# A change to a kernel

A Trainium2 kernel in raw Bass. Each change is traced through the code before it is run; then its result is given, and at the end why.

## The inputs

The reference program's inputs, by name, type and shape:

~~~text
x: float32 [3125, 128]
src: int32 [103125]
dst: int32 [103125]
edge_attr_32: float32 [103125, 32]
L0_gnn_Wq: float32 [256, 128]
L0_gnn_bq: float32 [256]
L0_gnn_Wk: float32 [256, 128]
L0_gnn_bk: float32 [256]
L0_gnn_Wv: float32 [256, 128]
L0_gnn_bv: float32 [256]
L0_gnn_We: float32 [256, 32]
L0_gnn_Wskip: float32 [128, 128]
L0_gnn_bskip: float32 [128]
L0_gnn_ln1_g: float32 [128]
L0_gnn_ln1_b: float32 [128]
L0_gnn_W1: float32 [256, 128]
L0_gnn_b1: float32 [256]
L0_gnn_W2: float32 [128, 256]
L0_gnn_b2: float32 [128]
L0_gnn_ln2_g: float32 [128]
L0_gnn_ln2_b: float32 [128]
L1_gnn_W0: float32 [128, 256]
L1_gnn_as0: float32 [4, 64]
L1_gnn_ad0: float32 [4, 64]
L1_gnn_b0: float32 [256]
L1_gnn_W1: float32 [256, 256]
L1_gnn_as1: float32 [4, 64]
L1_gnn_ad1: float32 [4, 64]
L1_gnn_b1: float32 [256]
L1_gnn_W2: float32 [256, 128]
L1_gnn_as2: float32 [4, 32]
L1_gnn_ad2: float32 [4, 32]
L1_gnn_b2: float32 [128]
L2_gnn_base_w_src: float32 [128, 128]
L2_gnn_spline_w_src: float32 [128, 128, 11]
L2_gnn_base_w_dst: float32 [128, 128]
L2_gnn_spline_w_dst: float32 [128, 128, 11]
L2_gnn_double_attn: float32 [1, 4, 32]
L2_gnn_bias: float32 [128]
L2_gnn_prelu_a: float32 []
L3_gnn_Wq: float32 [4, 128, 32]
L3_gnn_Wk: float32 [4, 128, 32]
L3_gnn_Wv: float32 [4, 128, 32]
~~~

## The kernel

This version passes the check below. Parts that the changes do not touch are left out, as marked.

~~~python
from contextlib import ExitStack
import numpy as np
import concourse.bass as bass
from concourse import mybir
F32 = mybir.dt.float32
I32 = mybir.dt.int32
ALU = mybir.AluOpType
ACT = mybir.ActivationFunctionType
X = mybir.AxisListType.X
P = 128
N = 3125
E = 103125
# ... lines 13 to 21 left out
G = 5
NG = NB // G
# ... lines 24 to 31 left out
S = CT // U
assert RT % CT == 0 and CT % U == 0 and U == 3
assert RT % UC == 0 and NB % G == 0 and RT % U == 0
class Ctx:
    def __init__(self, nc):
        self.nc = nc
        self.keep = ExitStack()
        self.gather_sems = {n: self.keep.enter_context(nc.semaphore(n)) for n in
                            ["dsts_in", "marked"] + [f"got{b}" for b in range(UC)] + [f"gathered{b}" for b in range(U)]}
    def sb(self, name, shape, dt=F32, stack=None):
        return (stack or self.keep).enter_context(self.nc.sbuf_tensor(name, shape, dt))
    def dram(self, name, shape, dt=F32):
        return self.nc.dram_tensor(name, shape, dt, kind="Internal").ap()
class Phase:
    def __init__(self, c, name):
        self.c, self.nc, self.name = c, c.nc, name
        self.stack = ExitStack()
        self.sems = {}
    def sem(self, name):
        if name in self.c.gather_sems:
            self.sems[name] = self.c.gather_sems[name]
        if name not in self.sems:
            self.sems[name] = self.stack.enter_context(self.nc.semaphore(f"{self.name}_{name}"))
        return self.sems[name]
    def sb(self, name, shape, dt=F32):
        return self.stack.enter_context(self.nc.sbuf_tensor(f"{self.name}_{name}", shape, dt))
    def ps(self, name, shape, dt=F32):
        return self.stack.enter_context(self.nc.psum_tensor(f"{self.name}_{name}", shape, dt))
    def close(self):
        used = [s for n, s in self.sems.items() if n in self.c.gather_sems]
        if used:
            self.nc.gpsimd.dma_reset(range(min(x.num for x in used), max(x.num for x in used) + 1))
        for sem in self.sems.values():
            self.nc.gpsimd.sem_clear(sem)
        self.nc.all_engine_barrier()
        self.stack.close()
class Chain:
    def __init__(self, eng, sem, steps=None):
        self.eng, self.sem, self.steps, self.k, self.base, self.first = eng, sem, steps, 0, 0, steps is None
        self.fixed = steps is not None
    def begin(self, i):
        if self.fixed:
            assert self.k in (0, self.steps), self.k
            self.base = i * self.steps
        elif isinstance(i, int):
            self.base, self.first = 0, True
        else:
            if self.first:
                self.steps = self.k
            self.base, self.first = i * self.steps, False
        self.k = 0
    def link(self, ins):
        self.k += 1
        ins.then_inc(self.sem, 1)
        self.eng.wait_ge(self.sem, self.base + self.k)
def loop(eng, n, body):
    body(0)
    if n > 1:
# ... lines 90 to 100 stand in the diff
    i_col = ph.sb("i_col", [P, NB], I32)
    i_256 = ph.sb("i_256", [P, 2 * P], I32)
# ... lines 103 to 108 left out
    before = ph.sb("before", [P, NB])
# ... lines 110 to 136 left out
    both = ph.sb("both", [RT, 2, P])
# ... lines 138 to 150 left out
    d_pen = c.dram("d_pen", [4, RT, P])
    stage = ph.sb("stage", [P, UC, 1], I32)
# ... lines 153 to 158 stand in the diff
    with nc.Block() as block:
        @block.gpsimd
        def _(g):
# ... lines 162 to 164 left out
            g.memset(T.ident[:], 0.0).then_inc(s("blank"), 1)
            g.memset(upper[:], 1.0).then_inc(s("blank"), 1)
            g.wait_ge(s("blank"), 2)
            g.affine_select(out=T.ident[:], in_=T.ident[:], compare_op=ALU.not_equal, fill=1.0, base=0,
# ... lines 169 to 172 left out
            for b in range(NB):
                g.indirect_dma_start(out=dsts[:, b, :], out_offset=None, in_=dst_rows[:, :],
# ... lines 175 to 182 left out
            def chunks(i):
                for b in range(UC):
                    reuse(g, s(f"diff{b}"), i)
                    reuse(g, s(f"kept{b}"), i)
                    g.wait_ge(s(f"stage_ready{b}"), i + 1)
                    g.nop(nofuse=True)
                    g.indirect_dma_start(out=got[:, b, :], out_offset=None, in_=chunk_ix[:, :],
                                         in_offset=bass.IndirectOffsetOnAxis(ap=stage[:, b, :], axis=0)
                                         ).then_inc(s(f"got{b}"), 16)
            loop(g, RT // UC, chunks)
        @block.sync
        def _(sp):
# ... lines 195 to 200 stand in the diff
            sp.dma_start(T.xs[0:N - (NB - 1) * P, NB - 1, :], x_in[(NB - 1) * P:N, :]).then_inc(s("x_in"), 16)
            sp.wait_ge(s("zeros"), 1)
# ... lines 203 to 210 left out
            sp.wait_ge(s("x_in"), 32)
# ... lines 212 to 222 left out
                             ).then_inc(s("pen_in"), 16)
            sp.wait_ge(s("pen_in"), 64)
# ... lines 225 to 230 stand in the diff
            pe.matmul(pt[0:NB, 1, 0:1], upper[:], last_rp[:], start=True, stop=True).then_inc(s("carry_ps"), 1)
# ... lines 232 to 237 stand in the diff
            pe.transpose(pt[0:RT, 5, 0:2], runT[:, 0:RT], T.ident[0:2, 0:2]).then_inc(s("carry2_ps"), 1)
            pe.wait_ge(s("row_cols"), 1)
            pe.transpose(pt[:, 0, 0:RT], both[:, 0, :], T.ident[0:RT, 0:RT]).then_inc(s("cols_ps"), 1)
            pe.transpose(pt[:, 1, 0:RT], chunk[:], T.ident[0:RT, 0:RT]).then_inc(s("cols_ps"), 1)
            pe.transpose(pt[:, 2, 0:RT], relT[:], T.ident[0:RT, 0:RT]).then_inc(s("cols_ps"), 1)
            pe.transpose(pt[0:1, 3, 0:RT], blk[:], T.ident[0:RT, 0:RT]).then_inc(s("cols_ps"), 1)
            pe.wait_ge(s("pens"), 1)
            pe.transpose(pt[:, 4, P:P + RT], later[:], T.ident[0:RT, 0:RT]).then_inc(s("pen_ps"), 1)
            pe.matmul(pt[0:RT, 5, 0:1], shift[:], pen[:, 0:1], start=True, stop=True).then_inc(s("pen_ps"), 1)
            pe.wait_ge(s("pens2"), 1)
            pe.matmul(pt[0:4, 6, 0:RT], pen_pre[:, P - 1:P].to_broadcast([RT, 4]), T.ident[0:RT, 0:RT],
# ... lines 249 to 254 stand in the diff
            ch.begin(0)
            v.memset(T.xs[:, NB - 1, :], 0.0).then_inc(s("x_pad"), 1)
            v.memset(zeros[:], 0.0).then_inc(s("zeros"), 1)
            v.memset(T.ones[:], 1.0)
            v.memset(fullE[:], float(E))
# ... lines 260 to 270 left out
            v.tensor_copy(shift[:, 0:RT - 1], T.ident[0:RT, 1:RT])
            for b in range(NB):
                ch.link(v.tensor_scalar(junk[:], heads[:], nid[:, b:b + 1], 0.0, ALU.is_lt, ALU.add,
# ... lines 274 to 279 stand in the diff
            v.scalar_tensor_tensor(start[:], tile_f[:], float(P), inside[:], ALU.mult, ALU.add
                                   ).then_inc(s("start"), 1)
# ... lines 282 to 292 left out
            ch.link(v.tensor_tensor_scan(rp[:], onesT[0:NB, :], rc[:], 0.0, ALU.mult, ALU.add))
# ... lines 294 to 299 left out
            v.tensor_tensor(offT[:], first_row[:], q[:, 0, :], ALU.subtract).then_inc(s("first_row"), 1)
            v.wait_ge(s("first_ps"), 2)
# ... lines 302 to 307 stand in the diff
            v.tensor_copy(rc_sb[:], run[:, :, P - 1]).then_inc(s("run"), 2)
            v.wait_ge(s("lastT_ps"), 1)
# ... lines 310 to 318 left out
            v.tensor_scalar(chunk[:], chunk[:], float(CHUNKS - 1), 0.0, ALU.min, ALU.max)
# ... lines 320 to 324 left out
            ch.link(v.tensor_scalar(blk128[:], blk[:], float(P), None, ALU.mult))
            v.tensor_scalar(relT[:], both[:, 0, :], blk128[:], None, ALU.subtract).then_inc(s("row_cols"), 1)
            v.wait_ge(s("row_cols"), 1)
            v.tensor_scalar(rel_far[:], relT[:], -float(P), None, ALU.add).then_inc(s("rel_far"), 1)
            ch.link(v.memset(new[0:1, 0:1], 1.0))
            ch.link(v.tensor_scalar(pen[:], new[:], LOW, None, ALU.mult))
            v.tensor_scalar(later[:], new[:], 0.0, NEG, ALU.is_equal, ALU.mult).then_inc(s("pens"), 1)
# ... lines 332 to 334 left out
            v.tensor_copy(T.ixs[:, :, K + 1], pt[:, 1, 0:RT]).then_inc(s("chunk_ix"), 1)
# ... lines 336 to 346 left out
            v.tensor_tensor_scan(pen_suf[:, ::-1], back, back, 0.0, ALU.min, ALU.min).then_inc(s("pens2"), 1)
            v.wait_ge(s("pen2_ps"), 2)
# ... lines 349 to 354 stand in the diff
                    t = i * UC + b
                    v.wait_ge(s(f"got{b}"), 16 * i + 16)
                    if not isinstance(i, int):
# ... lines 358 to 361 left out
                    v.tensor_scalar(T.mask[:, bass.ds(t * SLOTS, K)], differs[:, b, :], NEG, None, ALU.mult
                                    ).then_inc(s(f"mask{b}"), 1)
# ... lines 364 to 369 stand in the diff
                    t = i * UC + b
                    reuse(a, s(f"got{b}"), i, 16)
                    a.copy(stage[:, b, :], T.ixs[:, bass.ds(t, 1), K + 1]).then_inc(s(f"stage_ready{b}"), 1)
                for b in range(UC):
                    t = i * UC + b
# ... lines 375 to 380 stand in the diff
    ph = Phase(c, name)
    s = ph.sem
# ... lines 383 to 391 left out
    node = ph.sb("node", [P, U, node_w]) if kind != "gat" else None
# ... lines 393 to 418 left out
    sums_ps = ph.ps("sums_ps", [P, U, 512])
    if expand:
        own_w = src_w if kind == "gat" else node_w
        own_table = table if kind == "gat" else node_table
        nodes_sb = ph.sb("nodes_sb", [P, NB + 1, own_w])
        spare = T.acc[:, (NB + 1) * F:(NB + 1) * F + 4 * U * P].rearrange("p (m u n) -> p m u n", m=2, u=U)
        rel_rows, pick = spare[:, 0], spare[:, 1]
        merge_ps = ph.ps("merge_ps", [P, 4, 512])
        nodes_ps = merge_ps[:, 2:4, :]
    else:
        merge_ps = ph.ps("merge_ps", [P, 4, 512])
    def merge_pair(b, tail):
        if not wide:
            return merge_ps[:, b % 2, 0:2 * F].rearrange("p (o f) -> p o f", f=F)
# ... lines 433 to 441 stand in the diff
    def all_chunks(eng, edges, maxima, merge_only):
        edges(0, 0, None)
        with eng.Fori(1, S) as j:
            edges(j, j, None)
        with eng.Fori(1, NCH) as ch:
            maxima(ch - 1)
            edges(ch * S, 0, (ch - 1) * S)
            with eng.Fori(1, S) as j:
                edges(ch * S + j, j, (ch - 1) * S + j)
        maxima(NCH - 1)
        with eng.Fori(0, S) as j:
            merge_only((NCH - 1) * S + j, j)
    def gather_steps(eng, body):
        body(0)
        with eng.Fori(1, RT // U) as i:
            body(i)
    with nc.Block() as block:
        @block.sync
        def _(sp):
            def body(i):
                for b in range(U):
                    reuse(sp, s(f"gathered{b}"), i, 16 * gathers)
                    sp.dma_start(ix[:, b, :], T.ixs[:, bass.ds(i * U + b, 1), :].rearrange("p o k -> p (o k)")
                                 ).then_inc(s(f"ix_in{b}"), 16)
# ... lines 466 to 472 stand in the diff
                for b in range(U):
                    rel_in(0, b)
                sp.dma_start(nodes_sb[:, 0:NB, :], own_table.rearrange("(b p) w -> p b w", p=P)
                             ).then_inc(s("nodes_in"), 16)
            gather_steps(sp, body)
            if expand:
                for b in range(U):
                    sp.wait_ge(s(f"rel_in{b}"), 16 * (RT // U + 1))
        @block.gpsimd
        def _(g):
# ... lines 483 to 486 left out
            def body(i):
                for b in range(U):
                    reuse(g, s(f"messages{b}"), i)
                    g.wait_ge(s(f"ix_in{b}"), 16 * i + 16)
                    g.nop(nofuse=True)
                    if expand:
                        pass
                    elif kind == "gat":
                        gather(src[:, b, K, :], table[:, :], K, b)
                    else:
                        gather(node[:, b, :], node_table[:, :], K, b)
                    if kind == "conv":
                        gather(attr[:, b, :], chunk_attr[:, :], K + 1, b)
                    for k in range(K):
                        gather(src[:, b, k, :], table[:, :], k, b)
            gather_steps(g, body)
        @block.vector
        def _(v):
            ch = Chain(v, s("dve"))
            mc = Chain(v, s("dve_maxima"), 5 if whole_max else 11)
            def feature_logits(b):
                if kind == "conv":
                    pv = prod[:].rearrange("p k (h c) -> p k h c", h=H)
                    nv = node[:, b, :].rearrange("p (h c) -> p h c", h=H)
                    v.tensor_tensor(pv[:, :, :, 0:FEAT], bcast(src[:, b, :, :], [P, K, H, FEAT], 2),
                                    bcast(nv[:, :, 0:FEAT], [P, K, H, FEAT], 1), ALU.mult)
                    av = attr[:, b, :].rearrange("p (k c) -> p k c", k=K)
                    ch.link(v.tensor_tensor(pv[:, :, :, FEAT:C], bcast(av, [P, K, H, C - FEAT], 2),
                                            bcast(nv[:, :, FEAT:C], [P, K, H, C - FEAT], 1), ALU.mult))
# ... lines 516 to 521 left out
                elif kind == "dot":
                    ch.link(v.tensor_tensor(prod[:], src[:, b, :, 0:H * C],
                                            bcast(node[:, b, :], [P, K, H * C], 1), ALU.mult))
                    ch.link(v.tensor_reduce(lg[:], prod[:].rearrange("p k (h c) -> p k h c", h=H), X, ALU.add))
                elif kind == "gatv2":
                    ch.link(v.tensor_tensor(prod[:], src[:, b, :, :], bcast(node[:, b, :], [P, K, H * C], 1), ALU.add))
                    ch.link(v.scalar_tensor_tensor(act[:], prod[:], NEG_SLOPE, prod[:], ALU.mult, ALU.max))
                    ch.link(v.tensor_tensor(prod[:], act[:], bcast(vec[:], [P, K, H * C], 1), ALU.mult))
                    ch.link(v.tensor_reduce(raw[:], prod[:].rearrange("p k (h c) -> p k h c", h=H), X, ALU.add))
                    return
                ch.link(v.scalar_tensor_tensor(raw[:], lg[:], NEG_SLOPE, lg[:], ALU.mult, ALU.max))
# ... lines 533 to 536 left out
            def add(im, b, tail=False):
# ... lines 538 to 541 left out
                v.wait_ge(s("added"), t + U + 1)
                v.tensor_tensor(acc[:, bass.ds(block_of, 2), :], acc[:, bass.ds(block_of, 2), :], merge_pair(b, tail), ALU.add
# ... lines 544 to 550 stand in the diff
            def edges(i, j, im):
                ch.begin(i)
                for b in range(U):
                    t = i * U + b
                    v.wait_ge(s(f"gathered{b}"), (16 * i + 16) * gathers)
                    if expand:
                        v.wait_ge(s(f"nodes_kept{b}"), i + 1)
                    feature_logits(b)
                    ch.link(v.tensor_tensor(lg[:], raw[:], bcast(T.mask[:, bass.ds(t * SLOTS, KS)], [P, KS, H], 2), ALU.add))
                    reuse(v, s(f"tops_kept{b}"), i)
# ... lines 561 to 563 left out
                    if im is not None:
# ... lines 565 to 567 left out
                    v.wait_ge(s(f"weights{b}"), i + 1)
                    w = msg[:, b, :, :, C:C + 1]
                    if kind == "conv":
                        v.tensor_tensor(msg[:, b, :, :, 0:FEAT], bcast(src[:, b, :, :], [P, K, H, FEAT], 2),
                                        w.to_broadcast([P, K, H, FEAT]), ALU.mult)
                        av = attr[:, b, :].rearrange("p (k c) -> p k c", k=K)
                        last = v.tensor_tensor(msg[:, b, :, :, FEAT:C], bcast(av, [P, K, H, C - FEAT], 2),
                                               w.to_broadcast([P, K, H, C - FEAT]), ALU.mult)
                    else:
                        at = H * C if kind == "dot" else 0
                        val = src[:, b, :, at:at + H * C].rearrange("p k (h c) -> p k h c", h=H)
                        last = v.tensor_tensor(msg[:, b, :, :, 0:C], val, w.to_broadcast([P, KS, H, C]), ALU.mult)
# ... lines 580 to 583 left out
                    last.then_inc(s(f"messages{b}"), 1)
# ... lines 585 to 593 left out
            def node_maxima(cm):
# ... lines 595 to 650 left out
                v.tensor_tensor(own, own, bcast(shrink[:], [P, H, C + 1], 2), ALU.mult).then_inc(s("shrunk"), 1)
                v.wait_ge(s("shrunk"), cm + 1)
            def global_maximum(cm):
# ... lines 654 to 671 left out
                v.tensor_scalar(acc, acc, shrink[:, 1:2], None, ALU.mult).then_inc(s("shrunk"), 1)
# ... lines 673 to 685 left out
        def _(pe):
# ... lines 687 to 695 left out
            def own_nodes(n, b):
                block_of = pe.value_load(T.blk[0:1, bass.ds(n * U + b, 1)], min_val=0, max_val=NB - 1)
                pe.wait_ge(s(f"pick{b}"), n + 1)
# ... lines 699 to 705 stand in the diff
                                     nodes_sb[:, bass.ds(block_of + j, 1), :].rearrange("p o w -> p (o w)"),
                                     start=(j == 0), stop=(j == 1))
                last.then_inc(s(f"nodes_ps{b}"), 1)
            def edges(i, j, im):
                for b in range(U):
                    if im is not None:
                        merge(im, b)
                    pe.wait_ge(s(f"messages{b}"), i + 1)
                    reuse(pe, s(f"evacuated{b}"), i)
                    slots = [k for k in range(KS) if not halve or not K // 2 <= k < K]
                    for k in slots:
                        last = pe.matmul(sums_ps[:, b, 0:F], T.ident[:],
# ... lines 718 to 722 left out
            def merge_only(im, j):
                if expand:
                    for b in range(U):
                        pe.wait_ge(s(f"nodes_kept{b}"), RT // U + 1)
                for b in range(U):
                    merge(im, b, tail=True)
            def maxima(cm):
                pe.wait_ge(s("by_head"), cm + 1)
                if whole_max:
                    pe.transpose(mx_ps[0:1, 0:P], top1[:], T.ident[:]).then_inc(s("rows_T"), 1)
# ... lines 733 to 739 left out
                for d in range(2):
# ... lines 741 to 746 left out
                    pe.transpose(mx_ps[0:CT, 64 + 8 * d:64 + 8 * d + H], runs[:, d, d:d + CT], T.ident[0:H, 0:H]
# ... lines 748 to 750 left out
                for h in range(H):
                    pe.transpose(mx_ps[:, 128 + h * CT:128 + (h + 1) * CT], whole[:, h, :], T.ident[0:CT, 0:CT])
# ... lines 753 to 763 left out
        def _(a):
            def keep(i, b, slot):
                a.wait_ge(s(f"summed{b}"), i + 1)
                a.nop(nofuse=True)
                a.copy(ring[:, slot, :], sums_ps[:, b, 0:F]).then_inc(s(f"evacuated{b}"), 1)
            def scale(im, j, b):
# ... lines 770 to 773 left out
                for h in range(H):
                    own = slice(h * (C + 1), (h + 1) * (C + 1))
                    last = a.activation(scaled[:, b, own],
                                        ring[:, bass.ds(j * U + b, 1), own].rearrange("p o c -> p (o c)"), ACT.Copy,
# ... lines 778 to 784 stand in the diff
                       ).then_inc(s(f"nodes_kept{b}"), 1)
            def edges(i, j, im):
                for b in range(U):
                    t = i * U + b
                    a.wait_ge(s(f"logits{b}"), i + 1)
                    reuse(a, s(f"summed{b}"), i)
                    a.activation(msg[:, b, :, :, C], low[:, b, :, :], ACT.Exp).then_inc(s(f"weights{b}"), 1)
                    a.copy(T.m[:, bass.ds(t * H, H)], top[:, b, :]).then_inc(s(f"tops_kept{b}"), 1)
                    if b:
                        keep(i, b - 1, bass.ds(j * U + b - 1, 1))
                    elif isinstance(j, int) and im is not None:
                        keep(i - 1, U - 1, bass.ds(CT - 1, 1))
                    elif not isinstance(j, int):
                        keep(i - 1, U - 1, bass.ds(j * U - 1, 1))
                    if im is not None:
# ... lines 800 to 807 left out
            def maxima(cm):
                if isinstance(cm, int):
# ... lines 810 to 824 left out
                    keep_nodes(0, b)
            all_chunks(a, edges, maxima, merge_only)
# ... lines 827 to 837 stand in the diff
        self.mv = self.sb("mv", [P, G, 2])
        if H:
            F = H * (C + 1)
            self.acc = T.acc[:, 0:NB * F].rearrange("p (b h c) -> p b h c", h=H, c=C + 1)
    def group(self, ap, i):
        return ap[:, bass.ds(i * G, G)]
    def hT_slot(self, j):
        return self.pt[:, 5 + j // 4, (j % 4) * P:(j % 4) * P + P]
    def norm_vector(self, v, ch, i, src, out, tag, relu=False, gain=None, shift=None):
# ... lines 847 to 855 left out
        if gain is None:
            v.tensor_tensor(cen[:], src, bcast(mv[:, :, 0], [P, G, P], 2), ALU.subtract)
        else:
            for j in range(G):
                v.scalar_tensor_tensor(cen[:, j, :], src[:, j, :], mv[:, j, 0:1], gain[:], ALU.subtract, ALU.mult)
        v.wait_ge(s(f"{tag}_std"), i + 1)
        ch.link(v.reciprocal(small[:, 2, :], small[:, 2, :]))
        for j in range(G):
            rstd = small[:, 2, j:j + 1]
            if gain is None:
                last = v.tensor_scalar(out[:, j, :], cen[:, j, :], rstd, 0.0, ALU.mult, ALU.max)
            else:
                last = v.scalar_tensor_tensor(out[:, j, :], cen[:, j, :], rstd, shift[:], ALU.mult, ALU.add)
        return last
    def norm_scalar(self, a, i, tag):
        a.wait_ge(self.s(f"{tag}_var"), i + 1)
# ... lines 872 to 950 stand in the diff
        v.tensor_tensor(prod[:, side], w[:, :, 0:HC], bcast(vec[:], [P, parts, HC], 1), ALU.mult
# ... lines 952 to 956 left out
def node_after_conv(c, T, W, table):
    H, C, HC = 2, 160, 256
    d = Dense(c, T, "conv_out", H, C)
    s, pt = d.s, d.pt
# ... lines 961 to 963 left out
    w = {k: d.sb(k, shape) for k, (_, shape) in names.items()}
    w0 = d.sb("w0_full", [P, 1, HC + 8])
    vecs = {k: d.sb(k, [P, W[n].shape[-1]]) for k, n in
# ... lines 967 to 976 left out
    hT = d.sb("hT", [P, G, P])
# ... lines 978 to 988 left out
    with c.nc.Block() as block:
        @block.sync
        def _(sp):
            for k, (n, _) in names.items():
                sp.dma_start(w[k][:], W[n]).then_inc(s("weights_in"), 16)
            sp.dma_start(w0[:, 0, 0:HC], W["L1_W0"]).then_inc(s("weights_in"), 16)
            for k, t in vecs.items():
                sp.dma_start(t[:], W[vec_of[k]].partition_broadcast(P)).then_inc(s("weights_in"), 16)
            def body(i):
                sp.wait_ge(s("rows"), i + 1)
                sp.dma_start(rows_of(table, i), rows[:]).then_inc(s("rows_out"), 16)
            loop(sp, NG, body)
            sp.wait_ge(s("rows_out"), 16 * NG)
        @block.vector
        def _(v):
            ch = Chain(v, s("dve"))
            v.wait_ge(s("weights_in"), 16 * n_loads)
            project_weights(v, s, w0, HC, vecs["a_src"], vecs["a_dst"], prod)
            def body(i):
# ... lines 1008 to 1012 left out
                v.tensor_tensor(agg[:], acc, bcast(rden[:], [P, G, H, C + 1], 3), ALU.mult).then_inc(s("agg"), 1)
# ... lines 1014 to 1027 left out
                d.norm_vector(v, ch, i, x1[:], h[:], "ln3").then_inc(s("h"), 1)
            loop(v, NG, body)
        @block.tensor
        def _(pe):
            pe.wait_ge(s("weights_in"), 16 * n_loads)
# ... lines 1033 to 1079 left out
        def _(a):
            a.wait_ge(s("weights_in"), 16 * n_loads)
            def slots(out, tag, i):
                a.copy(out[:, 0:4, :], pt[:, 5, :].rearrange("p (g n) -> p g n", g=4))
                a.copy(out[:, 4, :], pt[:, 6, 0:P]).then_inc(s(tag), 1)
            def body(i):
                reuse(a, s("mixed"), i)
                reuse(a, s("h1"), i)
                a.copy(h0[:], d.group(T.hs, i)).then_inc(s("h0"), 1)
# ... lines 1089 to 1108 left out
                a.copy(rows[:], pt[:, 0:G, 0:HC + 8]).then_inc(s("rows"), 1)
            loop(a, NG, body)
    d.ph.close()
def node_between_gats(c, T, W, name, bias_n, w_n, as_n, ad_n, HC, table):
    H, C = 4, 64
    d = Dense(c, T, name, H, C)
    s, pt = d.s, d.pt
# ... lines 1116 to 1122 left out
    hT = d.sb("hT", [P, G, 2, P])
    rows = d.sb("rows", [P, G, HC + 8])
    prod = d.sb("prod", [P, 2, 2, HC])
    with c.nc.Block() as block:
        @block.sync
        def _(sp):
            sp.dma_start(w[:, :, 0:HC], W[w_n]).then_inc(s("weights_in"), 16)
            for k, t in vecs.items():
                sp.dma_start(t[:], W[vec_of[k]].partition_broadcast(P)).then_inc(s("weights_in"), 16)
            def body(i):
                sp.wait_ge(s("rows"), i + 1)
                sp.dma_start(rows_of(table, i), rows[:]).then_inc(s("rows_out"), 16)
            loop(sp, NG, body)
            sp.wait_ge(s("rows_out"), 16 * NG)
        @block.vector
        def _(v):
            ch = Chain(v, s("dve"))
            v.wait_ge(s("weights_in"), 64)
            project_weights(v, s, w, HC, vecs["a_src"], vecs["a_dst"], prod)
            def body(i):
                ch.begin(i)
                acc = d.group(d.acc, i)
                v.nop(nofuse=True)
                ch.link(v.tensor_copy(rden[:], acc[:, :, :, C]))
                ch.link(v.reciprocal(rden[:], rden[:]))
                ch.link(v.tensor_tensor(o[:].rearrange("p g (h c) -> p g h c", h=H), acc[:, :, :, 0:C],
                                        bcast(rden[:], [P, G, H, C], 3), ALU.mult))
                ch.link(v.tensor_tensor(o2[:], o[:], bcast(vecs["b"][:], [P, G, H * C], 1), ALU.add))
                reuse(v, s("hT_ps"), i)
                v.tensor_scalar(h[:], o2[:], 0.0, None, ALU.max).then_inc(s("h"), 1)
            loop(v, NG, body)
        @block.tensor
        def _(pe):
            pe.wait_ge(s("weights_in"), 64)
            pe.wait_ge(s("w_full"), 2)
            def body(i):
                reuse(pe, s("rows"), i)
                pe.wait_ge(s("h"), i + 1)
                for j in range(G):
                    for m in range(2):
                        last = pe.transpose(pt[:, j, m * P:(m + 1) * P], h[:, j, m * P:(m + 1) * P], T.ident[:])
                last.then_inc(s("hT_ps"), 1)
                pe.wait_ge(s("hT"), i + 1)
                for j in range(G):
                    for m in range(2):
                        last = pe.matmul(pt[:, j, 0:HC + 8], hT[:, j, m, :], w[:, m, :], start=(m == 0), stop=(m == 1))
                last.then_inc(s("xp_ps"), 1)
            loop(pe, NG, body)
        @block.scalar
        def _(a):
            def body(i):
                a.wait_ge(s("hT_ps"), i + 1)
                a.copy(hT[:], pt[:, 0:G, 0:256].rearrange("p g (m n) -> p g m n", m=2)).then_inc(s("hT"), 1)
                a.wait_ge(s("xp_ps"), i + 1)
                reuse(a, s("rows_out"), i, 16)
                a.copy(rows[:], pt[:, 0:G, 0:HC + 8]).then_inc(s("rows"), 1)
            loop(a, NG, body)
    d.ph.close()
KNOT0, BASES, STEP = 4, 7, 0.25
def node_kan(c, T, W, table, node_table):
    H, C = 4, 32
    d = Dense(c, T, "kan", H, C)
    s, pt = d.s, d.pt
# ... lines 1186 to 1195 left out
    hT = d.sb("hT", [P, G, P])
# ... lines 1197 to 1199 left out
        d.sb(n, [P, 2, BASES, P]) for n in ("dist", "near2", "near1", "square2", "square1", "cube2", "cube1")]
    far = dist
    feat = d.sb("feat", [P, G, 1 + BASES, P])
    both = d.sb("both", [P, G, 2 * P])
    with c.nc.Block() as block:
        @block.sync
        def _(sp):
            sp.dma_start(w[:], W["L2_w"]).then_inc(s("weights_in"), 16)
            sp.dma_start(b2[:], W["L1_b2"].partition_broadcast(P)).then_inc(s("weights_in"), 16)
            def body(i):
                sp.wait_ge(s("both"), i + 1)
                sp.dma_start(rows_of(table, i), both[:, :, 0:P]).then_inc(s("both_out"), 16)
                sp.dma_start(rows_of(node_table, i), both[:, :, P:2 * P]).then_inc(s("both_out"), 16)
            loop(sp, NG, body)
            sp.wait_ge(s("both_out"), 32 * NG)
        @block.vector
        def _(v):
# ... lines 1217 to 1224 left out
            v.wait_ge(s("weights_in"), 32)
            def body(i):
# ... lines 1227 to 1238 left out
                d.norm_vector(v, ch, i, x2[:], h[:], "ln").then_inc(s("h"), 1)
# ... lines 1240 to 1259 left out
        def _(pe):
            pe.wait_ge(s("weights_in"), 32)
            def body(i):
                pe.wait_ge(s("h"), i + 1)
                reuse(pe, s("hT"), i)
                for j in range(G):
                    last = pe.transpose(d.hT_slot(j), h[:, j, :], T.ident[:])
                last.then_inc(s("hT_ps"), 1)
                reuse(pe, s("both"), i)
                for j in range(G):
                    pe.wait_ge(s("splines"), i * G + j + 1)
                    for f in range(1 + BASES):
                        last = pe.matmul(pt[:, j, 0:2 * P], feat[:, j, f, :], w[:, f, :], start=(f == 0), stop=(f == BASES))
                last.then_inc(s("both_ps"), 1)
            loop(pe, NG, body)
        @block.scalar
        def _(a):
            ch = Chain(a, s("act"))
            def body(i):
# ... lines 1279 to 1281 left out
                a.copy(d.group(T.hs, i), h[:]).then_inc(s("hs"), 1)
                a.wait_ge(s("hT_ps"), i + 1)
                reuse(a, s("dist"), i, G)
                a.copy(hT[:, 0:4, :], pt[:, 5, :].rearrange("p (g n) -> p g n", g=4))
                a.copy(hT[:, 4, :], pt[:, 6, 0:P]).then_inc(s("hT"), 1)
                a.wait_ge(s("hT"), i + 1)
                a.activation(ex[:], hT[:], ACT.Exp, scale=-1.0).then_inc(s("ex"), 1)
# ... lines 1289 to 1302 left out
                a.copy(both[:], pt[:, 0:G, 0:2 * P]).then_inc(s("both"), 1)
            loop(a, NG, body)
    d.ph.close()
def node_after_kan(c, T, W, table, node_table):
    H, C = 4, 32
    d = Dense(c, T, "kan_out", H, C)
    s, pt = d.s, d.pt
# ... lines 1310 to 1319 left out
    hT = d.sb("hT", [P, G, P])
    qvk = d.sb("qvk", [P, G, 3 * P])
    with c.nc.Block() as block:
        @block.sync
        def _(sp):
            sp.dma_start(w[:], W["L3_w"]).then_inc(s("weights_in"), 16)
            sp.dma_start(bias[:], W["L2_bias"].partition_broadcast(P)).then_inc(s("weights_in"), 16)
            sp.dma_start(slope[:], W["L2_prelu_a"].partition_broadcast(P)).then_inc(s("weights_in"), 16)
            def body(i):
                sp.wait_ge(s("qvk"), i + 1)
                sp.dma_start(rows_of(table, i), qvk[:, :, 0:2 * P]).then_inc(s("qvk_out"), 16)
                sp.dma_start(rows_of(node_table, i), qvk[:, :, 2 * P:3 * P]).then_inc(s("qvk_out"), 16)
            loop(sp, NG, body)
            sp.wait_ge(s("qvk_out"), 32 * NG)
        @block.vector
        def _(v):
            ch = Chain(v, s("dve"))
            v.wait_ge(s("weights_in"), 48)
            def body(i):
# ... lines 1339 to 1352 left out
                d.norm_vector(v, ch, i, x3[:], h[:], "ln").then_inc(s("h"), 1)
            loop(v, NG, body)
        @block.tensor
        def _(pe):
            pe.wait_ge(s("weights_in"), 48)
            def body(i):
                pe.wait_ge(s("h"), i + 1)
                reuse(pe, s("qvk"), i)
                for j in range(G):
                    last = pe.transpose(pt[:, j, 3 * P:4 * P], h[:, j, :], T.ident[:])
                last.then_inc(s("hT_ps"), 1)
                pe.wait_ge(s("hT"), i + 1)
                for j in range(G):
                    last = pe.matmul(pt[:, j, 0:3 * P], hT[:, j, :], w[:], start=True, stop=True)
                last.then_inc(s("qvk_ps"), 1)
            loop(pe, NG, body)
        @block.scalar
        def _(a):
            def body(i):
                d.norm_scalar(a, i, "ln")
                a.wait_ge(s("hT_ps"), i + 1)
                a.copy(hT[:], pt[:, 0:G, 3 * P:4 * P]).then_inc(s("hT"), 1)
                a.wait_ge(s("qvk_ps"), i + 1)
                reuse(a, s("qvk_out"), i, 32)
                a.copy(qvk[:], pt[:, 0:G, 0:3 * P]).then_inc(s("qvk"), 1)
            loop(a, NG, body)
    d.ph.close()
def node_out(c, T, out):
    H, C = 4, 32
    F = H * (C + 1)
    ph = Phase(c, "out")
    s = ph.sem
# ... lines 1385 to 1389 left out
    with c.nc.Block() as block:
        @block.vector
        def _(v):
            ch = Chain(v, s("dve"))
            ch.begin(0)
            ch.link(v.tensor_scalar(den[:], acc[:, :, :, C], 1e-9, None, ALU.max))
            ch.link(v.reciprocal(rden[:], den[:]))
            ch.link(v.tensor_tensor(o[:].rearrange("p b (h c) -> p b h c", h=H), acc[:, :, :, 0:C],
                                    bcast(rden[:], [P, NB, H, C], 3), ALU.mult))
            v.tensor_tensor(res[:], T.xs[:], o[:], ALU.add).then_inc(s("res"), 1)
        @block.sync
        def _(sp):
            sp.wait_ge(s("res"), 1)
            sp.dma_start(out[0:(NB - 1) * P, :].rearrange("(b p) f -> p b f", p=P), res[:, 0:NB - 1, :]
                         ).then_inc(s("stored"), 16)
            sp.dma_start(out[(NB - 1) * P:N, :], res[0:N - (NB - 1) * P, NB - 1, :]).then_inc(s("stored"), 16)
            sp.wait_ge(s("stored"), 32)
    ph.close()
def load_vec(c, T, name, dst, src):
    ph = Phase(c, name)
    s = ph.sem
    with c.nc.Block() as block:
        @block.sync
        def _(sp):
            sp.dma_start(dst[:], src.partition_broadcast(P)).then_inc(s("in"), 16)
            sp.wait_ge(s("in"), 16)
    ph.close()
class Tables:
    pass
def build(nc, A, out):
    c = Ctx(nc)
    T = Tables()
    T.ident = c.sb("ident", [P, P])
    T.ones = c.sb("ones", [1, P])
    T.iota256 = c.sb("iota256", [P, 2 * P])
    T.xs = c.sb("xs", [P, NB, P])
    T.hs = c.sb("hs", [P, NB, P])
    T.ixs = c.sb("ixs", [P, RT, ROW_IX], I32)
    T.mask = c.sb("mask", [P, RT * SLOTS])
    T.rel = c.sb("rel", [P, RT])
    T.blk = c.sb("blk", [1, RT + U], I32)
    T.d_rel = c.dram("d_rel", [RT + U, 2 * P])
    T.pid = c.sb("pid", [P, 1])
    T.pen = c.sb("pen", [CT, NCH * P])
    T.pen_b = c.sb("pen_b", [CT, NCH * P])
    T.pen_pre = c.sb("pen_pre", [CT, NCH * P])
    T.pen_suf = c.sb("pen_suf", [CT, NCH * P])
    T.pen_tile = c.sb("pen_tile", [4, RT])
    T.pen_tile_b = c.sb("pen_tile_b", [4, RT])
# ... lines 1439 to 1451 stand in the diff
    node_between_gats(c, T, A, "mid0", "L1_b0", "L1_W1", "L1_as1", "L1_ad1", 256, tab[264])
    attention("gat1", 4, 64, 264, 0, "gat")
    node_between_gats(c, T, A, "mid1", "L1_b1", "L1_W2", "L1_as2", "L1_ad2", 128, tab[136])
    attention("gat2", 4, 32, 136, 0, "gat")
    node_kan(c, T, A, tab[128], node[128])
    load_vec(c, T, "att_in", att, A["L2_double_attn"])
    attention("gatv2", 4, 32, 128, 128, "gatv2", vec=att)
    node_after_kan(c, T, A, tab[256], node[128])
    attention("dot", 4, 32, 256, 128, "dot")
    node_out(c, T, out)
    c.keep.close()
def arrange(inputs):
# ... lines 1464 to 1474 left out
    out = {"x": a["x"],
           "chunk_ix": np.concatenate([src_c.reshape(CHUNKS, K), dst_c.reshape(CHUNKS, K)], axis=1),
           "dst_rows": dst_r.reshape(EROWS, P),
           "chunk_attr": ea.reshape(CHUNKS, K * 32),
           "L0_WqT": a["L0_gnn_Wq"].T, "L0_bq": a["L0_gnn_bq"].reshape(2, P).T,
           "L0_kx": np.concatenate([heads2(a["L0_gnn_Wk"]), heads2(a["L0_gnn_We"]),
# ... lines 1481 to 1503 left out
def kernel(**inputs):
# ... lines 1505 to 1508 left out
    A = {k[3:]: nc.dram_tensor(k, v.shape, mybir.dt.from_np(v.dtype), kind="ExternalInput").ap()
# ... lines 1510 to 1513 left out
~~~

## The check

Each version is built for the chip and then run in the instruction-level simulator with its race detector on. The run must end, and the outputs must be finite and agree with the reference within bounds. A version can fail by a data race, a semaphore race, a deadlock, NaN or inf, wrong values, a read of memory that it has not written, or a refusal by the build. The simulator fills memory that was never written with NaN and refuses most reads of bytes that still belong to an earlier tile. The race detector takes semaphore waits and drains, with what follows from them, as order. Queue order serves between TensorE's matmuls and transposes, except in the row-tile case below; on another engine it does not order a compute instruction's write after an earlier compute instruction's read, whatever the distance. It also counts as data races, when nothing orders them, two engines on one PSUM bank and 32-partition quadrant, reads included; two matmuls from different row tiles of one tiling mode into one bank and quadrant; and two Pool instructions in which different Q7 cores both read or both write the same 16 partitions, the cores being counted from each operand's start partition. A wait on an engine's compute instruction covers its earlier compute instructions. Most reads of SBUF or PSUM bytes last written under another tensor's name are refused, padding included.

## Change 1, to the kernel above

~~~diff
--- before.py
+++ after.py
@@ -90,11 +90,11 @@
         with eng.Fori(1, n) as i:
             body(i)
 def reuse(eng, sem, i, per_step=1):
-    if not isinstance(i, int):
+    if not (isinstance(i, int) and i == 0):
         eng.wait_ge(sem, i * per_step)
 def bcast(ap, shape, axis):
     return ap.unsqueeze(axis).to_broadcast(shape)
-def prepare(c, T, x_in, chunk_ix, dst_rows):
+def prepare(c, T, x_in, chunk_ix, dst_rows, W, table, node_table):
     nc = c.nc
     ph = Phase(c, "prep")
     s = ph.sem
@@ -153,6 +153,7 @@
     got = ph.sb("got", [P, UC, 2 * K], I32)
     differs = ph.sb("differs", [P, UC, K])
     pt = ph.ps("pt", [P, 8, 512])
+    node_in = NodeIn(c, T, ph, pt, W, table, node_table)
     d_heads = c.dram("d_heads", [EROWS], I32)
     d_start = c.dram("d_start", [NP_ + P])
     d_mark = c.dram("d_mark", [ROWS, 2])
@@ -195,6 +196,7 @@
             sp.dma_start(d_heads.unsqueeze(1), dst_rows[:, 0:1], allow_slow_non_contiguous=True).then_inc(s("heads_out"), 16)
             sp.wait_ge(s("heads_out"), 16)
             sp.dma_start(heads_i[:], d_heads.partition_broadcast(P)).then_inc(s("heads_in"), 16)
+            node_in.weights(sp)
             sp.wait_ge(s("x_pad"), 1)
             sp.dma_start(T.xs[:, 0:NB - 1, :],
                          x_in[0:(NB - 1) * P, :].rearrange("(b p) f -> p b f", p=P)).then_inc(s("x_in"), 16)
@@ -225,6 +227,9 @@
         @block.tensor
         def _(pe):
             pe.wait_ge(s("masks"), 2)
+            pe.wait_ge(s("weights_in"), 48)
+            node_in.tensor(pe, 0)
+            node_in.tensor(pe, 1)
             pe.wait_ge(s("start"), 1)
             pe.transpose(pt[0:NB, 0, 0:P], start[:], T.ident[:]).then_inc(s("startT_ps"), 1)
             pe.wait_ge(s("rows_summed"), 1)
@@ -232,6 +237,8 @@
             pe.wait_ge(s("first_row"), 2)
             pe.transpose(pt[:, 2, 0:NB], first_row[:], T.ident[0:NB, 0:NB]).then_inc(s("first_ps"), 1)
             pe.transpose(pt[:, 3, 0:NB], offT[:], T.ident[0:NB, 0:NB]).then_inc(s("first_ps"), 1)
+            node_in.tensor(pe, 2)
+            node_in.tensor(pe, 3)
             pe.wait_ge(s("run"), 2)
             pe.transpose(pt[0:2, 4, 0:RT], rc_sb[:], T.ident[0:RT, 0:RT]).then_inc(s("lastT_ps"), 1)
             pe.wait_ge(s("runT"), 1)
@@ -249,6 +256,7 @@
                       start=True, stop=True).then_inc(s("pen2_ps"), 1)
             pe.matmul(pt[0:4, 7, 0:RT], pen_suf[:, 0:1].to_broadcast([RT, 4]), T.ident[0:RT, 0:RT],
                       start=True, stop=True).then_inc(s("pen2_ps"), 1)
+            node_in.tensor(pe, 4)
         @block.vector
         def _(v):
             ch = Chain(v, s("dve"))
@@ -274,6 +282,11 @@
                                         accum_out=before[:, b:b + 1]))
             ch.link(v.tensor_scalar(tile_f[:], before[:], -1.0, 0.0, ALU.add, ALU.max))
             v.tensor_copy(tile_i[:], tile_f[:]).then_inc(s("tile_ready"), 1)
+            in_ch = Chain(v, s("dve_in"))
+            v.wait_ge(s("x_in"), 32)
+            v.wait_ge(s("weights_in"), 48)
+            node_in.vector(v, in_ch, 0)
+            node_in.vector(v, in_ch, 1)
             v.wait_ge(s("dsts_in"), NB * 16)
             ch.link(v.tensor_tensor(less[:], dsts[:], bcast(nid[:], [P, NB, P], 2), ALU.is_lt))
             ch.link(v.tensor_reduce(inside[:], less[:], X, ALU.add))
@@ -302,6 +315,8 @@
             v.tensor_copy(rp_i[:], pt[:, 2, 0:NB]).then_inc(s("marks_ready"), 1)
             v.tensor_copy(mark[:, :, 0], nid[:])
             v.tensor_copy(mark[:, :, 1], pt[:, 3, 0:NB]).then_inc(s("marks_ready"), 1)
+            node_in.vector(v, in_ch, 2)
+            node_in.vector(v, in_ch, 3)
             v.wait_ge(s("marks_in"), 16)
             for m in range(2):
                 ch.link(v.tensor_tensor_scan(run[:, m, :], marks[:, :, m], marks[:, :, m], 0.0, ALU.max, ALU.max))
@@ -349,6 +364,7 @@
             v.tensor_copy(T.pen_tile[:], pt[0:4, 6, 0:RT])
             ch.link(v.tensor_copy(T.pen_tile_b[:].rearrange("h (c t) -> h c t", t=CT)[:, :, ::-1],
                                   pt[0:4, 7, 0:RT].rearrange("h (c t) -> h c t", t=CT)))
+            node_in.vector(v, in_ch, 4)
             prep_k = ch.k
             def masks(i):
                 for b in range(UC):
@@ -364,6 +380,8 @@
             loop(v, RT // UC, masks)
         @block.scalar
         def _(a):
+            for i in range(NG):
+                node_in.scalar(a, i)
             a.wait_ge(s("chunk_ix"), 1)
             def copies(i):
                 for b in range(UC):
@@ -375,6 +393,8 @@
                     a.wait_ge(s(f"got{b}"), 16 * i + 16)
                     a.copy(T.ixs[:, bass.ds(t, 1), 0:K], got[:, b, 0:K].unsqueeze(1)).then_inc(s(f"kept{b}"), 1)
             loop(a, RT // UC, copies)
+            a.wait_ge(s("h_out"), 16 * NG)
+            a.wait_ge(s("td_out"), 16 * NG)
     ph.close()
 def message_pass(c, T, name, H, C, src_w, node_w, table, node_table, kind, chunk_attr=None, vec=None):
     nc = c.nc
@@ -433,9 +453,6 @@
         if expand and not tail:
             return merge_ps[:, 0:2, 0:F]
         return merge_ps[:, 2 * (b % 2):2 * (b % 2) + 2, 0:F]
-    def after_first(eng, sem, n):
-        if not (isinstance(n, int) and n == 0):
-            eng.wait_ge(sem, n)
     mx_ps = ph.ps("mx_ps", [P, 512])
     acc = T.acc[:, 0:(NB + 1) * F].rearrange("p (b f) -> p b f", f=F)
     whole_max = kind == "gatv2"
@@ -466,7 +483,7 @@
                     if expand:
                         rel_in(i + 1, b)
             def rel_in(n, b):
-                after_first(sp, s(f"pick{b}"), n)
+                reuse(sp, s(f"pick{b}"), n)
                 sp.dma_start(rel_rows[:, b, :], T.d_rel[bass.ds(n * U + b, 1), :].rearrange("o n -> (o n)")
                              .partition_broadcast(P)).then_inc(s(f"rel_in{b}"), 16)
             if expand:
@@ -544,7 +561,7 @@
                                 ).then_inc(s("added"), 1)
             def picks(n, b):
                 v.wait_ge(s(f"rel_in{b}"), 16 * n + 16)
-                after_first(v, s(f"nodes_ps{b}"), n)
+                reuse(v, s(f"nodes_ps{b}"), n)
                 v.nop(nofuse=True)
                 v.tensor_scalar(pick[:, b, :], rel_rows[:, b, :], T.pid[:], None, ALU.is_equal
                                 ).then_inc(s(f"pick{b}"), 1)
@@ -699,7 +716,7 @@
                 if b == 2:
                     pe.wait_ge(s("nodes_kept0"), n + 1)
                 else:
-                    after_first(pe, s(f"nodes_kept{(2, 1)[b]}"), n)
+                    reuse(pe, s(f"nodes_kept{(2, 1)[b]}"), n)
                 pe.nop(nofuse=True)
                 for j in range(2):
                     last = pe.matmul(nodes_ps[:, b % 2, 0:own_w], pick[:, b, j * P:(j + 1) * P],
@@ -778,7 +795,7 @@
                                         scale=T.factor[:, bass.ds(t * H + h, 1)])
                 last.then_inc(s(f"scaled{b}"), 1)
             def keep_nodes(n, b):
-                after_first(a, s(f"messages{b}"), n)
+                reuse(a, s(f"messages{b}"), n)
                 a.wait_ge(s(f"nodes_ps{b}"), n + 1)
                 a.nop(nofuse=True)
                 a.copy(src[:, b, K, :] if kind == "gat" else node[:, b, :], nodes_ps[:, b % 2, 0:own_w]
@@ -827,11 +844,11 @@
     ph.close()
 LN_EPS = 1e-5
 class Dense:
-    def __init__(self, c, T, name, H=0, C=0):
+    def __init__(self, c, T, name, H=0, C=0, ph=None, pt=None):
         self.c, self.T, self.nc = c, T, c.nc
-        self.ph = Phase(c, name)
+        self.ph = ph or Phase(c, name)
         self.s, self.sb = self.ph.sem, self.ph.sb
-        self.pt = self.ph.ps("pt", [P, 8, 512])
+        self.pt = self.ph.ps("pt", [P, 8, 512]) if pt is None else pt
         self.small = self.sb("small", [P, 3, G])
         self.cen = self.sb("cen", [P, G, P])
         self.stats = self.sb("stats", [P, G, 6])
@@ -872,79 +889,61 @@
         a.activation(self.small[:, 2, :], self.small[:, 1, :], ACT.Sqrt).then_inc(self.s(f"{tag}_std"), 1)
 def rows_of(table, i, n=G):
     return table[bass.ds(i * (G * P), n * P), :].rearrange("(b p) w -> p b w", p=P)
-def node_in(c, T, W, table, node_table):
-    d = Dense(c, T, "in")
-    s, pt = d.s, d.pt
-    h = d.sb("h", [P, G, P])
-    hT = d.sb("hT", [P, G, P])
-    wq = d.sb("wq", [P, 2 * P])
-    bq = d.sb("bq", [P, 2])
-    kx = d.sb("kx", [P, 2, 161])
-    qT = d.sb("qT", [P, G, 2, P])
-    td = d.sb("td", [P, G, 322])
-    with c.nc.Block() as block:
-        @block.sync
-        def _(sp):
-            for t, w in ((wq, "L0_WqT"), (bq, "L0_bq"), (kx, "L0_kx")):
-                sp.dma_start(t[:], W[w]).then_inc(s("weights_in"), 16)
-            def body(i):
-                sp.wait_ge(s("h"), i + 1)
-                sp.dma_start(rows_of(table, i), h[:]).then_inc(s("h_out"), 16)
-                sp.wait_ge(s("td"), i + 1)
-                sp.dma_start(rows_of(node_table, i), td[:]).then_inc(s("td_out"), 16)
-            loop(sp, NG, body)
-            sp.wait_ge(s("h_out"), 16 * NG)
-            sp.wait_ge(s("td_out"), 16 * NG)
-        @block.vector
-        def _(v):
-            ch = Chain(v, s("dve"))
-            v.wait_ge(s("weights_in"), 48)
-            def body(i):
-                ch.begin(i)
-                reuse(v, s("h_out"), i, 16)
-                reuse(v, s("hs"), i)
-                reuse(v, s("hT_ps"), i)
-                d.norm_vector(v, ch, i, d.group(T.xs, i), h[:], "ln", relu=True).then_inc(s("h"), 1)
-                v.wait_ge(s("qT_ps"), i + 1)
-                for m in range(2):
-                    last = v.tensor_scalar(qT[:, :, m, :], pt[:, 0:G, (1 + m) * P:(2 + m) * P], bq[:, m:m + 1],
-                                           float(P) ** -0.5, ALU.add, ALU.mult)
-                last.then_inc(s("qT"), 1)
-            loop(v, NG, body)
-        @block.tensor
-        def _(pe):
-            def body(i):
-                pe.wait_ge(s("h"), i + 1)
-                reuse(pe, s("td"), i)
-                for j in range(G):
-                    last = pe.transpose(pt[:, j, 0:P], h[:, j, :], T.ident[:])
-                last.then_inc(s("hT_ps"), 1)
-                pe.wait_ge(s("hT"), i + 1)
-                for j in range(G):
-                    for m in range(2):
-                        last = pe.matmul(pt[:, j, (1 + m) * P:(2 + m) * P], wq[:, m * P:(m + 1) * P], hT[:, j, :],
-                                         start=True, stop=True)
-                last.then_inc(s("qT_ps"), 1)
-                pe.wait_ge(s("qT"), i + 1)
-                for j in range(G):
-                    for m in range(2):
-                        last = pe.matmul(pt[:, j, m * 161:(m + 1) * 161], qT[:, j, m, :], kx[:, m, :],
-                                         start=True, stop=True)
-                last.then_inc(s("td_ps"), 1)
-            loop(pe, NG, body)
-        @block.scalar
-        def _(a):
-            def body(i):
-                d.norm_scalar(a, i, "ln")
-                a.wait_ge(s("h"), i + 1)
-                a.copy(d.group(T.hs, i), h[:]).then_inc(s("hs"), 1)
-                a.wait_ge(s("hT_ps"), i + 1)
-                a.copy(hT[:], pt[:, 0:G, 0:P]).then_inc(s("hT"), 1)
-                a.wait_ge(s("td_ps"), i + 1)
-                reuse(a, s("td_out"), i, 16)
-                a.copy(td[:], pt[:, 0:G, 0:322]).then_inc(s("td"), 1)
-            loop(a, NG, body)
-    d.ph.close()
+class NodeIn:
+    def __init__(self, c, T, ph, pt, W, table, node_table):
+        self.d = Dense(c, T, "in", ph=ph, pt=pt)
+        self.T, self.W, self.s, self.pt, self.table, self.node_table = T, W, ph.sem, pt, table, node_table
+        sb = ph.sb
+        self.h, self.hT = sb("h", [P, G, P]), sb("hT", [P, G, P])
+        self.wq, self.bq, self.kx = sb("wq", [P, 2 * P]), sb("bq", [P, 2]), sb("kx", [P, 2, 161])
+        self.qT = sb("qT", [P, G, 2, P])
+        self.td = sb("td", [P, G, 322])
+    def weights(self, sp):
+        for t, w in ((self.wq, "L0_WqT"), (self.bq, "L0_bq"), (self.kx, "L0_kx")):
+            sp.dma_start(t[:], self.W[w]).then_inc(self.s("weights_in"), 16)
+    def vector(self, v, ch, i):
+        s, d = self.s, self.d
+        reuse(v, s("h_out"), i, 16)
+        reuse(v, s("hs"), i)
+        reuse(v, s("hT_ps"), i)
+        d.norm_vector(v, ch, i, d.group(self.T.xs, i), self.h[:], "ln").then_inc(s("h"), 1)
+        v.wait_ge(s("qT_ps"), i + 1)
+        for m in range(2):
+            last = v.tensor_scalar(self.qT[:, :, m, :], self.pt[:, 0:G, (1 + m) * P:(2 + m) * P], self.bq[:, m:m + 1],
+                                   float(P) ** -0.5, ALU.add, ALU.mult)
+        last.then_inc(s("qT"), 1)
+    def tensor(self, pe, i):
+        s, pt = self.s, self.pt
+        pe.wait_ge(s("h"), i + 1)
+        reuse(pe, s("td"), i)
+        for j in range(G):
+            last = pe.transpose(pt[:, j, 0:P], self.h[:, j, :], self.T.ident[:])
+        last.then_inc(s("hT_ps"), 1)
+        pe.wait_ge(s("hT"), i + 1)
+        for j in range(G):
+            for m in range(2):
+                last = pe.matmul(pt[:, j, (1 + m) * P:(2 + m) * P], self.wq[:, m * P:(m + 1) * P], self.hT[:, j, :],
+                                 start=True, stop=True)
+        last.then_inc(s("qT_ps"), 1)
+        pe.wait_ge(s("qT"), i + 1)
+        for j in range(G):
+            for m in range(2):
+                last = pe.matmul(pt[:, j, m * 161:(m + 1) * 161], self.qT[:, j, m, :], self.kx[:, m, :],
+                                 start=True, stop=True)
+        last.then_inc(s("td_ps"), 1)
+    def scalar(self, a, i):
+        s, d, pt = self.s, self.d, self.pt
+        d.norm_scalar(a, i, "ln")
+        a.wait_ge(s("h"), i + 1)
+        a.dma_start(rows_of(self.table, i), self.h[:]).then_inc(s("h_out"), 16)
+        a.copy(d.group(self.T.hs, i), self.h[:]).then_inc(s("hs"), 1)
+        a.wait_ge(s("hT_ps"), i + 1)
+        a.copy(self.hT[:], pt[:, 0:G, 0:P]).then_inc(s("hT"), 1)
+        a.wait_ge(s("td_ps"), i + 1)
+        reuse(a, s("td_out"), i, 16)
+        a.copy(self.td[:], pt[:, 0:G, 0:322]).then_inc(s("td"), 1)
+        a.wait_ge(s("td"), i + 1)
+        a.dma_start(rows_of(self.node_table, i), self.td[:]).then_inc(s("td_out"), 16)
 def project_weights(v, s, w, HC, a_src, a_dst, prod, heads=4):
     parts = w.shape[1]
     for side, vec in enumerate((a_src, a_dst)):
@@ -1439,13 +1438,12 @@
     T.m = c.sb("m", [P, RT * 4])
     T.factor = c.sb("factor", [P, RT * 4])
     att = c.sb("att", [P, P])
-    prepare(c, T, A["x"], A["chunk_ix"], A["dst_rows"])
     T.acc = c.sb("acc", [P, (NB + 1) * 322])
     tab = {w: c.dram(f"tab{w}", [NP_, w]) for w in (128, 136, 256, 264)}
     node = {w: c.dram(f"node{w}", [NP_, w]) for w in (128, 322)}
     def attention(name, H, C, src_w, node_w, kind, **kw):
         message_pass(c, T, name, H, C, src_w, node_w, tab[src_w], node.get(node_w), kind, **kw)
-    node_in(c, T, A, tab[128], node[322])
+    prepare(c, T, A["x"], A["chunk_ix"], A["dst_rows"], A, tab[128], node[322])
     attention("conv", 2, 160, 128, 322, "conv", chunk_attr=A["chunk_attr"])
     node_after_conv(c, T, A, tab[264])
     attention("gat0", 4, 64, 264, 0, "gat")
~~~

### Trace

1. The diff, in order.
- `reuse` now skips only integer zero.
- `prepare` gains `W, table, node_table`.
- A `NodeIn` is made on `prepare`'s own `ph` and `pt` (8 banks).
- The sync queue loads three weights (`weights_in`, 48).
- TensorE gets `node_in.tensor` 0 and 1 before `startT`, 2 and 3 before `lastT`, and 4 last.
- VectorE gets `vector` 0 and 1 after `tile_ready`, 2 and 3 after the marks, 4 after `pen_tile_b`, with a new chain `dve_in`.
- ScalarE runs `scalar(0..4)` first and ends on `h_out` and `td_out` 80.
- `after_first` becomes `reuse` in four callers.
- `Dense` accepts `ph` and `pt`.
- `node_in` becomes `NodeIn`, its stores moved to the scalar queue.
- `T.acc` is allocated before `prepare`.

2. `reuse`: does the new rule break an old caller? `body(0)` still skips and register indices still wait. `after_first` had the identical test `isinstance(n, int) and n == 0`, so those four callers are unchanged. An integer such as `NCH - 1` could now wait for a count that the register form already demanded on earlier trips. Nothing printed shows a count that is unreachable.

3. Names and first writers. `h`, `hT`, `wq`, `bq`, `kx`, `qT`, `td` take the `prep_` prefix; `wq`, `bq`, `kx` are written by the sync DMAs, and both TensorE and VectorE wait for `weights_in` 48 (three times 16). `T.xs` is read after `x_in` 32, its pad after `x_pad`, which the same sync queue awaited before loading. `T.ident` is covered by `masks` 2, whose increments are in left-out lines. `relu=True` is dropped; the printed arm `gain is None` applies `0.0, ALU.max` regardless.

4. Space: `T.acc` takes 26·322·4 = 33,488 bytes per partition beside the prep tensors, and `NodeIn` adds roughly 2,560 (h) + 2,560 (hT) + 1,024 + 8 + 1,288 + 5,120 + 6,440 + 2,560 (cen), about 21.6 KB. The total cannot be formed because most prep declarations are left out. No printed line shows it near 208 KiB.

5. Can the new chain stall? `in_ch` never calls `begin`, so `base` is 0 and `k` grows over all five groups; each link waits for its own cumulative count on `prep_dve_in`. That is consistent. Group 0: VectorE produces statistics, ScalarE's `norm_scalar` answers `ln_std`, VectorE raises `h` to 1, TensorE transposes and raises `hT_ps`, ScalarE raises `hT`, TensorE raises `qT_ps`, VectorE raises `qT`, TensorE raises `td_ps`, ScalarE raises `td` to 1. Group 1: VectorE waits `h_out` 16, `hs` 1, `hT_ps` 1, all raised without needing VectorE further. TensorE waits `td` 1. Group 2 follows `first_ps`, and TensorE issues those transposes before `tensor(2)`, matching VectorE's order. Group 4 follows `pen2_ps` on both. ScalarE's `chunk_ix` wait comes after group 4, and VectorE reaches `chunk_ix` before group 4. No cycle appears.

6. DMA semaphores: the `h_out` store i is issued after `h` = i+1, which VectorE raises only after `h_out` 16·i. The `td_out` store i follows `reuse(a, s("td_out"), i, 16)`. One store per semaphore is in flight, so neither count is ambiguous.

7. PSUM sharing, first junction. `tensor(1)` ends with matmuls into `pt[:, j, m * 161:(m + 1) * 161]`, j = 0..4, raising `td_ps` to 2. ScalarE then runs `a.copy(self.td[:], pt[:, 0:G, 0:322]).then_inc(s("td"), 1)`, reading banks 0 to 4 on all partitions. TensorE's next lines are `pe.wait_ge(s("start"), 1)` and `pe.transpose(pt[0:NB, 0, 0:P], start[:], T.ident[:])`, which writes bank 0, quadrant 0 (25 partitions, columns 0 to 127). Is that write ordered after the ScalarE read?

8. Test through `start`. VectorE raises it after `vector(1)`, `dsts_in`, `less`, and `inside`, and all those lines are printed. The last ScalarE facts that VectorE acquires are `h_out` 16, `hs` 1 and `ln_std` 2, all issued before the second `td` copy. Its last step, `qT` 2, even precedes the `td` matmuls. `dsts_in` comes from the gathers, whose printed prerequisite is `tile_ready`, raised before group 0; whatever those gathers wait for in left-out lines could at most be earlier VectorE or sync work, as ScalarE's printed increments at this point feed only `NodeIn`.

9. Test through TensorE itself. Its own waits before `startT` reach `td` ≥ 1, from `reuse(pe, s("td"), 1)`. `td` ≥ 2 is demanded only at `tensor(2)`, after `startT`, the carry matmul and the `first_ps` transposes. `td` = 2 is exactly the copy in question, so no wait covers it.

10. Consequence: the transpose into bank 0 can overlap ScalarE's read, and overwrites `td` columns 0 to 127 of block 5 on partitions 0 to 24. The Trainium skill's PSUM page says two engines on one bank and 32-partition quadrant at once raise a collision, reads included, and that the hardware does not arbitrate. VectorE's later use of `startT` in bank 0 meets the same unfinished ScalarE read.

11. Second junction: after `tensor(3)`, TensorE waits `run` 2 and transposes into `pt[0:2, 4, 0:RT]`, while the copy for `td` = 4 reads bank 4. `run` follows `marks_in` and the scan, neither of which needs that copy in a printed line. The same gap appears there.

12. Other direction: VectorE's reads of `pt[:, 2, 0:NB]` and `pt[:, 3, 0:NB]` precede `vector(2)`, and `tensor(2)` awaits `h` 3, which covers them. The reads of banks 6 and 7 precede `h` 5. Those close.

13. Weighing: order, chain and DMA counts hold, and no deadlock is seen. The unguarded PSUM reuse between the `td` copy of group 1 and the `startT` transpose lies in fully printed lines and is unordered on every schedule, so a detector that takes only waits and drains, with what follows from them, as order should report it. Forecast: a data race on PSUM bank 0.

Verdict before the run: it fails with a data race (chance of passing: 4 in 100).

### Result

The version failed with a data race.

~~~text
PsumBankConflict: PSUM bank conflict (core 0): PE WRITE(prep_pt) and the earlier Activation READ(prep_pt) both use PSUM bank 0, partitions 0-31, and nothing orders them: the earlier instruction is Activation instruction #11 and engine PE is only synchronized with Activation instructions through #10.
Prior Instruction I-979 : ACT TensorCopy wait:S[prep_td_out]>=16 out=[dt.float32@prep_td_set:[[1610, 128], [1, 1610]]] in=[dt.float32@prep_pt_set:[[4096, 128], [512, 5], [1, 322]]]  update:S[prep_td]++1
Current Instruction I-395 :  PE Matmult wait:S[prep_start]>=1 out=[dt.float32@prep_pt_set:[[4096, 25], [1, 128]]] in=[dt.float32@ident_set:[[128, 128], [1, 128]], dt.float32@prep_start_set:[[25, 128], [1, 25]]] start_tensor_calc=True stop_tensor_calc=True is_transpose=True tile_size=(128, 32) tile_position=(0, 0)  update:S[prep_startT_ps]++1
~~~

## Trying a fix

Steps 7 to 10 found it: I-395 is the `startT` transpose, writing bank 0, partitions 0-31; I-979, Activation #11, is the `td` copy of group 1, while TensorE is synchronized only through #10. Step 11 names the twin on bank 4. TensorE needs `td` 2 and 4.

~~~diff
--- before.py
+++ after.py
@@ -231,4 +231,5 @@
             node_in.tensor(pe, 0)
             node_in.tensor(pe, 1)
+            pe.wait_ge(s("td"), 2)
             pe.wait_ge(s("start"), 1)
             pe.transpose(pt[0:NB, 0, 0:P], start[:], T.ident[:]).then_inc(s("startT_ps"), 1)
@@ -240,4 +241,5 @@
             node_in.tensor(pe, 2)
             node_in.tensor(pe, 3)
+            pe.wait_ge(s("td"), 4)
             pe.wait_ge(s("run"), 2)
             pe.transpose(pt[0:2, 4, 0:RT], rc_sb[:], T.ident[0:RT, 0:RT]).then_inc(s("lastT_ps"), 1)
~~~

Each wait puts ScalarE's last read of banks 0 to 4 before the transposes that follow, and VectorE inherits that through their semaphores. `td` 2 and 4 need only groups already issued and `td_out` 16 and 48, so no cycle forms; the next `td` increment comes after each wait. No memory is added. Group 4 has no later bank user. The remaining risk is a second fault that stopping at bank 0 hid, perhaps in left-out lines. Chance of passing: 80 in 100.

The patched version passed the check.

The pass confirms both waits together; neither was tested alone, and the patched version was not run on a chip. The patch cures the fault, giving up only the overlap of the two `td` copies with the transposes that follow. Each wait could also stand just before its transpose, after the wait for `start` or `run`. In the cause, "writing bank 0, partitions 0-31" is too wide: the output has 25 partitions inside that quadrant.

## Why change 1 failed

The deciding rule, that two engines must be ordered on one PSUM bank and quadrant, reads included, comes from the check and the Trainium skill's PSUM page. Before the change `node_in` had its own phase: its own loop alone reused these banks there, and `close()` with its barrier came before any other phase. That page says an overlap raises `PSUM_COLLISION` with wrong data, so a chip is exposed too; an actual overlap there was not run.

The trace in hindsight. The forecast was right, and by the reported pair: steps 7 and 9 decided it, above all step 9's "`td` ≥ 2 is demanded only at `tensor(2)`".

Step 8 is false in "The last ScalarE facts that VectorE acquires are `h_out` 16, `hs` 1 and `ln_std` 2": `qT_ps` 2 also carries `hT` 2, still before the copy. Its "printed prerequisite is `tile_ready`" is unsupported as well: only the increment of `tile_ready` is printed, and no printed line shows the gathers waiting for it.

Step 2 is unsupported in "a count that the register form already demanded": printed register calls of `maxima` reach `NCH - 2`, not `NCH - 1`, and the bodies are left out.

Step 10's VectorE use of `startT` rests on left-out lines. Step 11's second gap, at bank 4, follows from the printed lines but was not reached by the failing run; the patched version closes it with `td` 4. The pass settles space and deadlock for the patched version.

To carry over. When a loop body that guards PSUM reuse only at its next trip is split up and interleaved with other work on the same banks, check for each junction that the next access by another engine to the bank and quadrant that the last trip's evacuating copy reads is ordered after that copy, by its own wait or through other semaphores.
